# A change to a kernel

A Trainium2 kernel in raw Bass. Each change is traced through the code before it is run; then its result is given, and at the end why.

## The inputs

From the reference program:

~~~python
kernel_name = 'mk_recurrent_d4_jaxref_r8_752bb3'
~~~

The reference program's inputs, by name, type and shape:

~~~text
L0_attn_query: float32 [4, 1024, 128]
L0_attn_in_proj_w: float32 [384, 128]
L0_attn_out_proj_w: float32 [128, 128]
L0_ffn_W_r: float32 [128, 128]
L0_ffn_W_k: float32 [128, 128]
L0_ffn_W_v: float32 [128, 128]
L0_ffn_mu_r: float32 [128]
L0_ffn_mu_k: float32 [128]
L1_attn_Wq: float32 [128, 128]
L1_attn_bq: float32 [128]
L1_attn_Wk: float32 [128, 128]
L1_attn_bk: float32 [128]
L1_attn_Wv: float32 [128, 128]
L1_attn_bv: float32 [128]
L1_attn_Wo: float32 [128, 128]
L1_attn_bo: float32 [128]
L1_ffn_Wg: float32 [128, 8]
L1_ffn_bg: float32 [8]
L1_ffn_W1: float32 [8, 128, 256]
L1_ffn_b1: float32 [8, 256]
L1_ffn_W2: float32 [8, 256, 128]
L1_ffn_b2: float32 [8, 128]
L2_attn_Wq: float32 [128, 128]
L2_attn_bq: float32 [128]
L2_attn_Wk: float32 [128, 128]
L2_attn_bk: float32 [128]
L2_attn_Wv: float32 [128, 128]
L2_attn_bv: float32 [128]
L2_attn_Wo: float32 [128, 128]
L2_attn_bo: float32 [128]
L2_attn_W1: float32 [128, 512]
L2_attn_b1: float32 [512]
L2_attn_W2: float32 [512, 128]
L2_attn_b2: float32 [128]
L2_attn_g1: float32 [128]
L2_attn_beta1: float32 [128]
L2_attn_g2: float32 [128]
L2_attn_beta2: float32 [128]
L2_ffn_gate_w: float32 [128, 8]
L2_ffn_gate_b: float32 [8]
L2_ffn_w1: float32 [8, 128, 512]
L2_ffn_b1: float32 [8, 512]
L2_ffn_w2: float32 [8, 512, 128]
L2_ffn_b2: float32 [8, 128]
L3_attn_ln_w: float32 [128]
L3_attn_ln_b: float32 [128]
L3_attn_in_proj_w: float32 [644, 128]
L3_attn_conv_w: float32 [384, 4]
L3_attn_conv_b: float32 [384]
L3_attn_dt_bias: float32 [4]
L3_attn_A_log: float32 [4]
L3_attn_Dvec: float32 [4]
L3_attn_rms_w: float32 [256]
L3_attn_out_proj_w: float32 [128, 256]
L3_ffn_wqkv: float32 [2, 128, 1536]
L3_ffn_q_scale: float32 [2, 64]
L3_ffn_k_scale: float32 [2, 64]
L3_ffn_wo: float32 [2, 512, 128]
L3_ffn_ln_g: float32 [2, 128]
L3_ffn_ln_b: float32 [2, 128]
L3_ffn_w1: float32 [2, 128, 682]
L3_ffn_b1: float32 [2, 682]
L3_ffn_w2: float32 [2, 341, 128]
L3_ffn_b2: float32 [2, 128]
~~~

## The kernel

This version passes the check below. Parts that the changes do not touch are left out, as marked.

~~~python
from contextlib import ExitStack, contextmanager
import numpy as np
import concourse.bass as bass
from concourse import mybir
F32 = mybir.dt.float32
BF16 = mybir.dt.bfloat16
U32 = mybir.dt.uint32
ALU = mybir.AluOpType
ACT = mybir.ActivationFunctionType
AX = mybir.AxisListType
B, T, C = 4, 1024, 128
P = 128
NT = T // P
HALF = 512
NH, DH = 16, 8
GH = 4
# ... lines 17 to 129 left out
def local_tables():
    D, W = 64, 64
    half = np.arange(0, D, 2)
    fr = np.arange(T)[:, None] / 10000.0 ** (half / D)[None, :]
    sc = ((half + 0.4 * D) / (1.4 * D))[None, :] ** ((np.arange(T) - T // 2) / (W // 2))[:, None]
# ... lines 135 to 148 left out
        S = {n: sems.enter_context(self.nc.semaphore(f"{kind}_{n}_{self.n}")) for n in names}
        self.stale, before = self.stale_next, self.sems_before
# ... lines 151 to 167 left out
def weave(*streams):
    heads = [[next(s, None), s] for s in streams]
    while True:
# ... lines 171 to 173 left out
        first = min(left, key=lambda h: h[0])
        first[0] = next(first[1], None)
def load_constants(net):
    nc = net.nc
    with net.phase("load", ["landed", "done"]) as (S, blk), blk as block:
        @block.sync
        def _(sp):
            for dst, src in net.loads:
                sp.dma_start(dst, src).then_inc(S["landed"], 16)
            sp.wait_ge(S["landed"], 16 * len(net.loads))
        @block.vector
        def _(dve):
            dve.wait_ge(S["landed"], 16 * len(net.loads))
# ... lines 187 to 189 left out
def layer_norm(net, src, dst_tok=None, dst_ch=None, gamma=None, beta=None, load=None, settle=None):
    nc = net.nc
    with net.phase("ln", ["landed", "stat", "var", "std", "rstd", "norm", "turned"]) as (S, blk):
# ... lines 193 to 200 left out
        with blk as block:
            @block.sync
            def _(sp):
# ... lines 204 to 206 left out
                if load is not None:
                    sp.dma_start(src[:, :, :], load).then_inc(S["landed"], 16)
            @block.vector
            def _(dve):
                if load is not None:
                    dve.wait_ge(S["landed"], 16)
# ... lines 213 to 218 left out
                nc.vector.tensor_scalar(std[:, :], mv[:, :, 1], EPS, None, ALU.add).then_inc(S["var"], 1)
# ... lines 220 to 246 left out
def attention_memory(net):
    with ExitStack() as keep:
        def kept(name, shape, dt=F32):
            return keep.enter_context(net.nc.sbuf_tensor(f"{name}_{net.n}", shape, dt))
        net.qs = [kept(f"qs{i}", [P, 2, GH, HALF], BF16) for i in range(2)]
        net.ks = [kept(f"ks{i}", [P, GH, T], BF16) for i in range(2)]
        net.prob = kept("prob", [P, PROBS, GH, HALF])
        net.vst = kept("vst", [P, 2, NT, GH, 32])
        net.mhalf = kept("mhalf", [P, 2, GH, 4, 2])
        net.mrow = kept("mrow", [P, 2, GH * 4])
        net.neg = kept("neg", [GH * 4, 2, 3, P], BF16)
        net.nrest = kept("nrest", [GH * 4, P])
        net.osb = kept("osb", [P, 2, HALF])
        net.rec = kept("rec", [P, 4, GH])
        net.small = kept("ffn_small", [P, SMALL])
        yield
PROBS = 3
SMALL = 3720
def load_stack(net, sp, g, landed):
    for r in range(3):
        for i in range(2):
            sp.dma_start(net.qs[g % 2][24 * r:24 * r + 24, i, :, :],
                         net.q_scr[GH * g:GH * g + GH, :, :, i * HALF:(i + 1) * HALF].rearrange("h a d t -> (a d) h t")).then_inc(landed, 16)
        sp.dma_start(net.ks[g % 2][24 * r:24 * r + 24, :, :],
# ... lines 271 to 277 stand in the diff
        self.land = 17.0 if rope else 12.0
        flat = net.prob[:, :, :, :].rearrange("p b h c -> p (b h c)")
        self.part = [net.qs[1][:, :, :, :].rearrange("p i h c -> p (i h c)")[:, 0:3 * T].rearrange("p (a t) -> p a t", a=3),
                     net.ks[1][:, 0:3, :]]
        self.ta = flat[:, 0:2 * T].rearrange("p (u c) -> p u c", u=4)
        self.tb = flat[:, 2 * T:3 * T].rearrange("p (u c) -> p u c", u=2)
        self.rest = net.vst[:, :, :, :, :].rearrange("p b t h d -> p (b t h d)").rearrange("p (u c) -> p u c", u=4)
    def start(self, S, pa, pb, pv):
        self.S, self.pa, self.pb, self.pv = S, pa, pb, pv
    def tensor(self, pe):
        nc, S, w = self.net.nc, self.S, self.w
        for u, (m, c) in enumerate(self.units):
            yield 0.2 + 1.8 * u
            x = self.src_ch[:, c * HALF:(c + 1) * HALF]
            if u >= 2:
                pe.wait_ge(S["value"], u - 1)
# ... lines 294 to 296 left out
            last.then_inc(S["product"], 1)
        for t in range(NT):
# ... lines 299 to 302 left out
            if t % 4 == 3:
                last.then_inc(S["vmm"], 1)
    def vector(self, dve):
        net, nc, S, bias, bias_s = self.net, self.net.nc, self.S, self.bias, self.bias_s
        ta, tb, rest = self.ta, self.tb, self.rest
        for u, (m, c) in enumerate(self.units):
            cs = slice(c * HALF, (c + 1) * HALF)
            yield 2.0 + 1.9 * u
            dve.wait_ge(S["product"], u + 1)
            if self.rope:
                bq = 0.0 if bias is None else bias["qk"[m]]
                bs = 0.0 if bias_s is None else bias_s["qk"[m]]
                if u >= 2:
                    dve.wait_ge(S["sum"], u - 1)
                nc.vector.scalar_tensor_tensor(out=tb[:, u % 2, :], in0=self.pb[u % 2], scalar=bs, in1=net.rope_sin[:, cs],
                                               op0=ALU.add, op1=ALU.mult).then_inc(S["s"], 1)
                nc.vector.scalar_tensor_tensor(out=rest[:, u, :], in0=self.pa[u % 2], scalar=bq, in1=net.rope_cos[:, cs],
                                               op0=ALU.add, op1=ALU.mult).then_inc(S["value"], 1)
                dve.wait_ge(S["s"], u + 1)
                dve.wait_ge(S["value"], u + 1)
                nc.vector.tensor_tensor(ta[:, u, :], rest[:, u, :], tb[:, u % 2, :], ALU.add).then_inc(S["sum"], 1)
            else:
                nc.vector.tensor_scalar(ta[:, u, :], self.pa[u % 2], bias["qk"[m]], None, ALU.add).then_inc(S["value"], 1)
        for i in range(2):
            yield 10.5 + i
            dve.wait_ge(S["vmm"], i + 1)
            dst = net.v_tok[:, 4 * i:4 * i + 4, :]
            src = self.pv[i].rearrange("p (t c) -> p t c", t=4)
            if bias is None:
                nc.vector.tensor_copy(dst, src).then_inc(S["vout"], 1)
            else:
                nc.vector.tensor_tensor(dst, src, bias["v"].unsqueeze(1).broadcast_to([P, 4, C]), ALU.add).then_inc(S["vout"], 1)
    def scalar(self, act):
        nc, S, part = self.net.nc, self.S, self.part
        steps = sorted([(3.5 + 1.9 * u, 0, u) for u in range(4)] + [(6.3 + 1.9 * u, 1, u) for u in range(4)])
        for at, a, u in steps:
            m, c = self.units[u]
            cs = slice(c * HALF, (c + 1) * HALF)
            yield at
            if a == 0:
                act.wait_ge(S["sum" if self.rope else "value"], u + 1)
                nc.scalar.activation(part[m][:, 0, cs], self.ta[:, u, :], ACT.Copy).then_inc(S["p1"], 1)
# ... lines 345 to 350 stand in the diff
        nc.gpsimd.memset(net.ks[0][64:96, :, :].bitcast(U32), 0x3F803F80).then_inc(S["ones"], 1)
        pool.wait_ge(S["ones"], 1)
        steps = sorted([(4.7 + 1.9 * u, 0, u) for u in range(4)] + [(7.4 + 1.9 * u, 1, u) for u in range(4)])
        for at, a, u in steps:
            m, c = self.units[u]
            cs = slice(c * HALF, (c + 1) * HALF)
            yield at
            if a == 0:
                pool.wait_ge(S["p1"], u + 1)
                nc.gpsimd.tensor_tensor(self.rest[:, u, :], self.ta[:, u, :], part[m][:, 0, cs], ALU.subtract).then_inc(S["r1"], 1)
            else:
                pool.wait_ge(S["p2"], u + 1)
                nc.gpsimd.tensor_tensor(part[m][:, 2, cs], self.rest[:, u, :], part[m][:, 1, cs], ALU.subtract).then_inc(S["p3"], 1)
        yield self.land + 6.0
        pool.wait_ge(S["k_others"], 16 * 5)
# ... lines 366 to 374 stand in the diff
        for a in range(5):
            sp.dma_start(net.k_scr[0:GH, a], part[1][first, a % 3, :]).then_inc(S["k_first"], 16)
        sp.wait_ge(S["ones"], 1)
        sp.wait_ge(S["k_first"], 16 * 5)
# ... lines 379 to 398 stand in the diff
    def __init__(self, marks):
        self.marks = marks
    def at(self, y):
        return y + sum(n for m, n in self.marks if m <= y)
    def inside(self, i, share):
        return self.marks[i][0] + sum(n for _, n in self.marks[:i]) + 0.99 * share * self.marks[i][1]
NEG = 5.0
def attention_layer(net, mode, scale, proj, ffn):
    nc = net.nc
    R = 9 * DH
# ... lines 409 to 413 left out
    def queries_of(kt):
        return {"full": (0, T), "causal": (kt * P, T), "band": (kt * P, min(kt + 3, NT) * P)}[mode]
    blocks, opens, closes = [], [], []
    for e, (g, hf) in enumerate(batches):
        opens.append(len(blocks))
        for kt in range(NT):
            lo, hi = queries_of(kt)
            q0, q1 = max(lo, hf * HALF), min(hi, (hf + 1) * HALF)
            if q0 < q1:
                blocks.append((e, kt, q0, q1))
        closes.append(len(blocks) - 1)
    pieces = []
    for b, (e, kt, q0, q1) in enumerate(blocks):
# ... lines 427 to 429 left out
    for e, (g, hf) in enumerate(batches):
        row = []
        for t in range(4 * hf, 4 * hf + 4):
            lo, hi = keys_of(t)
            for i, k0 in enumerate(range(lo, hi, HALF)):
# ... lines 435 to 437 left out
                row += [(t, k0, k1, h, n, i) for h in range(0, GH, n)]
        fills.append(row)
    fills_before = [sum(len(r) for r in fills[:e]) for e in range(NB + 1)]
    def score_masks(kt, q0, q1):
        lo = queries_of(kt)[0]
# ... lines 443 to 455 left out
    def block_cost(b):
        _, kt, q0, q1 = blocks[b]
        return 4 * ((q1 - q0) / 2400 + 0.05 * len(score_masks(kt, q0, q1))) + max(0.4, (q1 - q0) * 0.00195)
# ... lines 459 to 463 left out
    max_time = [sum(map(reduce_cost, r)) + 1.4 for r in fills] + [0.0]
    pe_time = [sum(block_cost(b) for b in range(opens[e], closes[e] + 1)) + sum(map(fill_cost, fills[e + 1] if e + 1 < NB else []))
# ... lines 466 to 471 left out
    for b, (e, *_) in enumerate(blocks):
        if b == opens[e]:
            spent, whole = 0.0, sum(block_cost(x) for x in range(opens[e], closes[e] + 1))
# ... lines 475 to 512 left out
    for i, (_, kind, e, _) in enumerate(side):
        if kind == "out":
            turned[e] = i + 1
    names = ["stored", "stack0", "stack1", "neg_landed", "mx_full", "mx_used", "combined", "neg", "neg_step", "scores", "exped", "summed",
             "o_copied", "v_ready", "v_init", "init", "recip"]
    with net.phase("att", names + proj.names + ffn.names) as (S, blk):
        net.stale_next = net.stale_next + ffn.used_up
        qs, ks, prob, vst, mhalf, mrow, neg, nrest, osb, rec = (net.qs, net.ks, net.prob, net.vst, net.mhalf, net.mrow, net.neg,
# ... lines 521 to 531 left out
        def transfers(sp):
            yield -2.0
            net.clear_previous(sp)
            for e, (g, hf) in enumerate(batches):
# ... lines 536 to 541 left out
                for a in range(3):
                    sp.dma_start(qs[g % 2][R + a:R + a + 1, hf, :, :], neg[:, hf, a, :]).then_inc(S["neg_landed"], 16)
                if hf == 0 and 1 <= g and g + 1 < NG:
                    yield clock.at(begin[e]) + 0.6
                    sp.wait_ge(S["scores"], GH * (closes[e - 1] + 1))
                    load_stack(net, sp, g + 1, stack[(g + 1) % 2])
            sp.wait_ge(S["neg_landed"], 48 * NB)
        def scores(pe):
            def values(b):
                e, kt, q0, q1 = blocks[b]
# ... lines 552 to 556 left out
                pe.wait_ge(S["exped"], GH * (b + 1))
# ... lines 558 to 562 left out
            for b, (e, kt, q0, q1) in enumerate(blocks):
                g, hf = batches[e]
                for h in range(GH):
# ... lines 566 to 569 left out
                    if u == 0:
                        pe.wait_ge(S["value"], 4)
                        pe.wait_ge(S["vout"], 2)
# ... lines 573 to 585 left out
        def maxima(pe):
            for i, (at, kind, e, n) in enumerate(side):
# ... lines 588 to 594 left out
                if kind == "fill":
                    t, k0, k1, h0, heads, _ = fills[e][n]
                    w = k1 - k0
                    if hf == 0 and n == 0:
                        if g == 0:
                            pe.wait_ge(S["first"], 16 * 6)
                            pe.wait_ge(S["vmm"], 2)
                        else:
                            pe.wait_ge(stack[g % 2], stacked(g))
                    if e == 1 and n == 0:
                        pe.wait_ge(S["second"], 16 * 3)
# ... lines 606 to 613 left out
                elif kind == "max":
                    pe.wait_ge(S["combined"], e + 1)
                    nc.tensor.transpose(bank[0:GH * 4, 0:P], mrow[:, hf, :], net.ident).then_inc(S["mx_full"], 1)
# ... lines 617 to 621 left out
        def exponentials(act):
            for b, (e, kt, q0, q1) in enumerate(blocks):
                for h in range(GH):
# ... lines 625 to 627 left out
                    if u == 0:
                        act.wait_ge(S["p3"], 4)
# ... lines 630 to 642 left out
        def reductions(dve):
# ... lines 644 to 646 left out
            small = outs = 0
            for i, (at, kind, e, n) in enumerate(side):
# ... lines 649 to 651 left out
                if kind == "fill":
                    t, k0, k1, h0, heads, part = fills[e][n]
# ... lines 654 to 659 left out
                elif kind == "max":
# ... lines 661 to 668 left out
                    dve.wait_ge(S["neg_step"], small + 1)
                    nc.vector.scalar_tensor_tensor(out=nrest[:, :], in0=m, scalar=-1.0, in1=neg[:, hf, 0, :],
                                                   op0=ALU.mult, op1=ALU.subtract).then_inc(S["neg_step"], 1)
                    dve.wait_ge(S["neg_step"], small + 2)
                    nc.vector.tensor_copy(neg[:, hf, 1, :], nrest[:, :]).then_inc(S["neg_step"], 1)
                    dve.wait_ge(S["neg_step"], small + 3)
# ... lines 675 to 678 left out
                else:
# ... lines 680 to 682 left out
                    nc.vector.reciprocal(rec[:, :, :], o[:, :, :, DH]).then_inc(S["recip"], 1)
# ... lines 684 to 688 left out
        def stationary_values(pool):
            yield max(proj.land, 14.0)
            pool.wait_ge(S["p3"], 4)
            nc.gpsimd.memset(vst[:, :, :, :, :], 0.0).then_inc(S["v_init"], 1)
            pool.wait_ge(S["v_init"], 1)
            nc.gpsimd.memset(vst[:, :, :, :, DH:DH + 1].rearrange("p b t h o -> p (b t h) o"), 1.0).then_inc(S["v_init"], 1)
            pool.wait_ge(S["v_init"], 2)
            for g in range(NG):
                yield clock.at(begin[2 * g - 2] + 3.0) if g >= 2 else max(proj.land, 14.0) + 1.0
                if g == 0:
                    pool.wait_ge(S["vout"], 2)
                if g >= 2:
                    pool.wait_ge(S["summed"], closes[2 * g - 3] + 1)
                nc.gpsimd.tensor_copy(vst[:, g % 2, :, :, 0:DH],
                                      net.v_tok[:, :, g * GH * DH:(g + 1) * GH * DH].rearrange(
                                          "p t (h d) -> p t h d", h=GH)).then_inc(S["v_ready"], 1)
# ... lines 705 to 720 left out
def linear_tok(net, src_tok, w, dst_tok, bias=None, plus=None):
    nc = net.nc
    with net.phase("lin", ["turned", "ch", "product", "added"]) as (S, blk):
# ... lines 724 to 726 left out
        with blk as block:
# ... lines 728 to 731 left out
            def _(pe):
# ... lines 733 to 736 left out
                for i in range(2):
# ... lines 738 to 741 left out
                    last.then_inc(S["product"], 1)
# ... lines 743 to 748 left out
            def _(dve):
                for i in range(2):
                    dve.wait_ge(S["product"], i + 1)
# ... lines 752 to 755 left out
                    else:
                        nc.vector.tensor_tensor(d, o, bias.unsqueeze(1).broadcast_to([P, 4, C]), ALU.add).then_inc(S["added"], 1)
                if plus is not None:
                    dve.wait_ge(S["added"], 2)
                    nc.vector.tensor_tensor(dst_tok[:, :, :], dst_tok[:, :, :], plus[:, :, :], ALU.add).then_inc(S["added"], 1)
def gate_update(net, g_tok):
    nc = net.nc
    with net.phase("gate", ["silu", "product", "sum"]) as (S, blk):
        act_g = net.tmp("act_g", [P, NT, C])
        with blk as block:
# ... lines 766 to 773 left out
            def _(dve):
                for i in range(2):
                    ts = slice(4 * i, 4 * i + 4)
                    dve.wait_ge(S["silu"], i + 1)
                    nc.vector.tensor_tensor(act_g[:, ts, :], act_g[:, ts, :], net.s_tok[:, ts, :], ALU.mult).then_inc(S["product"], 1)
                    dve.wait_ge(S["product"], i + 1)
                    nc.vector.tensor_tensor(net.x_tok[:, ts, :], net.x_tok[:, ts, :], act_g[:, ts, :], ALU.add).then_inc(S["sum"], 1)
class RwkvFfn:
# ... lines 782 to 784 left out
        self.net, self.out_tok, self.used_up = net, out_tok, []
# ... lines 786 to 792 left out
        self.S = S
    def transfers(self, sp):
        net, S = self.net, self.S
# ... lines 796 to 804 left out
    def vector(self, dve):
        net, nc, S, W = self.net, self.net.nc, self.S, self.net.W
# ... lines 807 to 812 left out
        for mix, mu, done in ((self.xk, "l0_mu_k", S["mix_k"]), (self.xr, "l0_mu_r", S["mix_r"])):
            for i in range(2):
                cs = slice(i * HALF, (i + 1) * HALF)
                nc.vector.scalar_tensor_tensor(out=mix[:, cs], in0=diff[:, cs], scalar=W(mu), in1=prev[:, cs],
                                               op0=ALU.mult, op1=ALU.add).then_inc(done, 1)
        for i in range(2):
            yield 15.0 + i
            cs = slice(i * HALF, (i + 1) * HALF)
# ... lines 821 to 829 left out
        nc, S = self.net.nc, self.S
# ... lines 831 to 839 left out
        nc, S, W = self.net.nc, self.S, self.net.W
# ... lines 841 to 882 left out
        net, S, E = self.net, self.S, self.E
# ... lines 884 to 889 left out
        S = self.S
        yield 2.0
        act.wait_ge(S["ff_soft"], 3)
        self.net.nc.scalar.activation(self.lg, self.lg, ACT.Exp, scale=1.0 / temp).then_inc(S["ff_exp"], 1)
    def route_vector(self, dve, gate_b):
        net, nc, S, E = self.net, self.net.nc, self.S, self.E
# ... lines 896 to 933 left out
        self.net, self.out_tok = net, out_tok
        self.used_up = [net.early["w_experts"]]
        self.units = [(e, c) for e in range(self.E) for c in range(2)]
        cut = Cut(net.small)
# ... lines 938 to 941 left out
        cut = Cut(net.stream, 4096)
# ... lines 943 to 949 left out
        self.S, self.clock = S, clock
# ... lines 951 to 955 left out
        net, S = self.net, self.S
# ... lines 957 to 963 left out
        net, nc, S, E = self.net, self.net.nc, self.S, self.E
# ... lines 965 to 967 left out
        per = lambda a: a.broadcast_to([P, NT, E])
# ... lines 969 to 1005 left out
        nc, S = self.net.nc, self.S
# ... lines 1007 to 1018 left out
        net, nc, S, W, E = self.net, self.net.nc, self.S, self.net.W, self.E
# ... lines 1020 to 1112 left out
        self.net, self.out_tok = net, out_tok
# ... lines 1114 to 1116 left out
        cut = Cut(net.small)
# ... lines 1118 to 1137 left out
        self.S, self.clock = S, clock
# ... lines 1139 to 1145 left out
        net, S = self.net, self.S
# ... lines 1147 to 1153 left out
        net, nc, S, E, CAP = self.net, self.net.nc, self.S, self.E, self.CAP
# ... lines 1155 to 1173 left out
        net, nc, S, E, CAP = self.net, self.net.nc, self.S, self.E, self.CAP
# ... lines 1175 to 1225 left out
        nc, S, CAP, FB = self.net.nc, self.S, self.CAP, self.FB
# ... lines 1227 to 1238 left out
        net, nc, S, W, E, CAP, FB = self.net, self.net.nc, self.S, self.net.W, self.E, self.CAP, self.FB
# ... lines 1240 to 1245 left out
        nc.tensor.matmul(self.bank[:, 0, tot:2 * tot], net.K("ones"), masks, start=True, stop=True).then_inc(S["ff_cum"], 1)
# ... lines 1247 to 1298 left out
def mamba(net, tables):
    nc, W = net.nc, net.W
    H, D, N = 4, 64, 64
    DI = H * D
    blocks = [(0, 128), (128, 128), (256, N), (320, N)]
    with ExitStack() as keep:
# ... lines 1305 to 1314 left out
        with net.phase("m_proj", ["zero", "pre", "padded", "conv", "silu", "turned", "tok", "zmm", "z", "dtmm", "step", "exp", "ln", "nega"]) as (S, blk):
# ... lines 1316 to 1339 left out
            with blk as block:
# ... lines 1341 to 1347 left out
                def _(pe):
                    def pre(j):
                        c0, m = blocks[j]
# ... lines 1351 to 1398 left out
                def _(dve):
                    dve.wait_ge(S["dtmm"], 1)
                    nc.vector.tensor_tensor(u[:, :, :], pdt[:, :, :], W("l3_dtb").unsqueeze(1).broadcast_to([P, NT, H]), ALU.add).then_inc(S["step"], 1)
# ... lines 1402 to 1404 left out
                    nc.vector.tensor_scalar(v[:, :, :], e[:, :, :], 1.0, None, ALU.add).then_inc(S["step"], 1)
# ... lines 1406 to 1422 left out
                    for j, (c0, m) in enumerate(blocks):
# ... lines 1424 to 1428 left out
                        nc.vector.tensor_scalar(dst, src[:, 0:T], cw[:, 0:1], W(f"l3_cb{j}"), ALU.mult, ALU.add).then_inc(S["conv"], 1)
                        for k in range(1, 4):
                            dve.wait_ge(S["conv"], 4 * j + k)
                            nc.vector.scalar_tensor_tensor(out=dst, in0=src[:, k:k + T], scalar=cw[:, k:k + 1], in1=dst,
                                                           op0=ALU.mult, op1=ALU.add).then_inc(S["conv"], 1)
                        if j >= 1:
                            to_tok(dve, j - 1)
        with net.phase("m_decay", ["cums", "step", "exp", "state0"]) as (S, blk):
# ... lines 1437 to 1445 left out
            with blk as block:
# ... lines 1447 to 1450 left out
                def _(pe):
                    flat = da[:, :, :].rearrange("p t h -> p (t h)")
                    nc.tensor.matmul(pcum[:, 0:NT * H], net.K("tri"), flat, start=True, stop=True)
                    nc.tensor.matmul(pcum[:, NT * H:2 * NT * H], net.K("ones"), flat, start=True, stop=True).then_inc(S["cums"], 1)
# ... lines 1455 to 1476 left out
        with net.phase("m_scan", ["skip", "skipped", "gated", "sq", "rows", "diff", "decay", "gmm", "mt", "intra", "inter", "smm", "scaled", "state", "part", "y"]) as (S, blk):
            ex = net.tmp("ex", [P, 2, H, P])
            mt = net.tmp("mt", [P, 2, H, P])
            part = net.tmp("part", [P, 2, DI])
# ... lines 1481 to 1486 left out
            with blk as block:
# ... lines 1488 to 1491 left out
                def _(pool):
                    for t in range(NT):
                        nc.gpsimd.tensor_tensor(x_tok[:, t, :].rearrange("p (h d) -> p h d", h=H), x_tok[:, t, :].rearrange("p (h d) -> p h d", h=H),
                                                W("l3_dv").unsqueeze(2).broadcast_to([P, H, D]), ALU.mult).then_inc(S["skip"], 1)
                        pool.wait_ge(S["skip"], t + 1)
                        pool.wait_ge(S["y"], t + 1)
                        nc.gpsimd.tensor_tensor(y_tok[:, t, :], y_tok[:, t, :], x_tok[:, t, :], ALU.add).then_inc(S["skipped"], 1)
# ... lines 1499 to 1532 left out
                def _(act):
                    def squares(t):
                        act.wait_ge(S["gated"], t + 1)
                        if t >= 2:
                            act.wait_ge(S["sq"], t - 1)
                        nc.scalar.activation(junk[:, t % 2, :], y_tok[:, t, :], ACT.Square, accum_out=ss[:, t:t + 1]).then_inc(S["sq"], 1)
# ... lines 1539 to 1546 left out
                def _(dve):
# ... lines 1548 to 1554 left out
                    def output(t):
                        dve.wait_ge(S["inter"], t + 1)
                        nc.vector.tensor_tensor(hd(part[:, t % 2, :]), hd(py[:, t % 2, DI:2 * DI]), ecum[:, t, :].unsqueeze(2).broadcast_to([P, H, D]),
                                                ALU.mult).then_inc(S["part"], 1)
                        dve.wait_ge(S["part"], t + 1)
                        nc.vector.tensor_tensor(y_tok[:, t, :], py[:, t % 2, 0:DI], part[:, t % 2, :], ALU.add).then_inc(S["y"], 1)
                    differences(0)
                    for t in range(NT):
# ... lines 1563 to 1572 left out
                        nc.vector.tensor_tensor(hd(sdec[:, :]), hd(state[:, (t + 1) % 2, :]), etot[0:N, t, :].unsqueeze(2).broadcast_to([N, H, D]),
# ... lines 1574 to 1578 left out
                        nc.vector.tensor_tensor(state[:, t % 2, :], pn[0:N, t % 2, 0:DI], sdec[:, :], ALU.add).then_inc(S["state"], 1)
# ... lines 1580 to 1582 left out
        with net.phase("m_out", ["step", "std", "normed", "turned", "ch", "mm", "done", "tabs"]) as (S, blk):
# ... lines 1584 to 1587 left out
            with blk as block:
# ... lines 1589 to 1594 left out
                def _(dve):
# ... lines 1596 to 1600 left out
                    step(nc.vector.tensor_scalar(ss[:, :], ss[:, :], 1.0 / DI, EPS, ALU.mult, ALU.add))
# ... lines 1602 to 1606 left out
                    for i in range(2):
                        dve.wait_ge(S["mm"], i + 1)
                        nc.vector.tensor_tensor(net.s_tok[:, 4 * i:4 * i + 4, :], po[:, i, :].rearrange("p (t c) -> p t c", t=4),
                                                net.xn_tok[:, 4 * i:4 * i + 4, :], ALU.add).then_inc(S["done"], 1)
# ... lines 1611 to 1632 left out
def shift_tokens(net, src, dst):
    nc = net.nc
    HC = C // 2
    with net.phase("shift", ["mm", "low", "high"]) as (S, blk):
        ps = net.psum("ps", [P, NT, HC])
        with blk as block:
# ... lines 1639 to 1642 left out
            def _(pe):
                for t in range(NT):
                    last = nc.tensor.matmul(ps[:, t, :], net.K("shift"), src[:, t, HC:C], start=True, stop=(t == 0))
                    if t > 0:
                        last = nc.tensor.matmul(ps[:, t, :], net.K("carry"), src[:, t - 1, HC:C], start=False, stop=True)
# ... lines 1648 to 1655 left out
def local_block(net, d):
    nc, W = net.nc, net.W
    H, D = 8, 64
    IN = H * D
    WINDOW = 64
    HID = 341
    hb = [(0, 128), (128, 128), (256, 85)]
    with ExitStack() as keep:
        def kept(name, shape):
            return keep.enter_context(nc.sbuf_tensor(f"{name}{d}", shape, F32))
        v_l = kept("lv", [P, NT, IN])
        qt = kept("lqt", [P, H // 2, T])
# ... lines 1668 to 1674 stand in the diff
            sq = net.tmp("sq", [P, 2, 2, HALF])
            rk = net.tmp("rk", [P, 2, 4 * 4])
            pab = net.psum("pab", [P, 2, 2, HALF])
            pv = net.psum("pv", [P, 2, IN])
            pss = net.psum("pss", [P, HALF])
            prk = net.psum("prk", [P, HALF])
            ch = net.xn_ch
            low, high = slice(0, C // 2), slice(C // 2, C)
# ... lines 1683 to 1716 stand in the diff
                            pe.wait_ge(S["kinv"], n // 2 + 1)
                            if n >= 2:
                                pe.wait_ge(S["unit"], 2 * (n // 2))
                            for t in range(4):
                                for b in range(4):
                                    last = nc.tensor.matmul(prk[32 * b:32 * b + 32, t * P:(t + 1) * P],
                                                            rk[:, n // 2 % 2, 4 * t + b:4 * t + b + 1].broadcast_to([P, 32]), net.ident,
                                                            start=True, stop=True)
                            last.then_inc(S["spread"], 1)
# ... lines 1726 to 1729 left out
                    pe.wait_ge(S["first"], 1)
                    for n, (m, g, i) in enumerate(pairs):
                        if n == 0 or i != pairs[n - 1][2]:
                            pe.wait_ge(S["ch_lo"], i + 1)
                            pe.wait_ge(S["ch_hi"], i + 1)
                        if n >= 2:
                            pe.wait_ge(S["prod"], 4 * (n - 1))
                            pe.wait_ge(S["sq"], 2 * (n - 1))
                        for s in range(2):
                            c0 = m * IN + (2 * g + s) * P
                            last = nc.tensor.matmul(pab[:, n % 2, s, :], W(f"l3_wqkv{d}")[:, c0:c0 + P], ch[:, i * HALF:(i + 1) * HALF],
# ... lines 1741 to 1747 left out
                        nc.tensor.matmul(pv[:, n % 2, :], ch[:, n * P:(n + 1) * P], W(f"l3_wqkv{d}")[:, 2 * IN:3 * IN], start=True,
                                         stop=True).then_inc(S["vmm"], 1)
                        if n >= 1:
                            sums(n - 1)
                        if n >= 2:
                            spread(n - 2)
                    spread(NT - 2)
                    sums(NT - 1)
                @block.scalar
                def _(act):
                    def norms(n):
                        if pairs[n][0] == 1:
                            act.wait_ge(S["sums"], n + 1)
                            if n >= 4:
                                act.wait_ge(S["spread"], n // 2 - 1)
                            nc.scalar.activation(rk[:, n // 2 % 2, :], pss[:, ksum:ksum + 16], ACT.Sqrt).then_inc(S["kstd"], 1)
                    for i in range(2):
                        act.wait_ge(S["turned"], i + 1)
                        nc.scalar.activation(ch[low, i * HALF:(i + 1) * HALF], pv[low, i, :], ACT.Copy).then_inc(S["ch_lo"], 1)
                    for n in range(NT):
                        act.wait_ge(S["qkmm"], n + 1)
                        if n >= 2:
                            act.wait_ge(S["sums"], n - 1)
                        for s in range(2):
                            nc.scalar.activation(sq[:, n % 2, s, :], pab[:, n % 2, s, :], ACT.Square).then_inc(S["sq"], 1)
                        if n >= 1:
# ... lines 1774 to 1781 stand in the diff
                        if pairs[n][0] == 1:
                            r = rk[:, n // 2 % 2, :]
                            dve.wait_ge(S["kstd"], n // 2 + 1)
                            nc.vector.tensor_scalar(r, r, 1e-12, None, ALU.max).then_inc(S["clamp"], 1)
                            dve.wait_ge(S["clamp"], n // 2 + 1)
                            nc.vector.reciprocal(r, r).then_inc(S["kinv"], 1)
                    def units(n):
                        if pairs[n][0] == 1:
                            dve.wait_ge(S["spread"], n // 2 + 1)
                            for s in range(2):
                                dve.wait_ge(S["rot"], 2 * n + s + 1)
                                nc.vector.tensor_tensor(o[:, n % 4, s, :], prk[:, :], o[:, n % 4, s, :], ALU.mult).then_inc(S["unit"], 1)
                    nc.vector.memset(ch[high, 0:1], 0.0).then_inc(S["first"], 1)
# ... lines 1795 to 1798 left out
                    for n, (m, g, i) in enumerate(pairs):
                        cos, sin = (net.tabs[:, 2 * m + k, i * HALF:(i + 1) * HALF] for k in range(2))
                        dve.wait_ge(S["qkmm"], n + 1)
                        if n >= 2:
                            dve.wait_ge(S["rot"], 2 * (n - 1))
                        if n >= 4:
                            dve.wait_ge(placed[n % 4], 128)
                        for s in range(2):
                            dve.wait_ge(S["sq"], 2 * n + s + 1)
# ... lines 1808 to 1810 left out
                                                               op1=ALU.mult).then_inc(S["prod"], 1)
                        if n >= 1:
                            inverses(n - 1)
                        if n >= 2:
                            units(n - 2)
                    units(NT - 2)
                    dve.wait_ge(S["qstd"], 1)
                    nc.vector.tensor_scalar(rq[:, :], rq[:, :], 1e-12, None, ALU.max).then_inc(S["small"], 1)
                    dve.wait_ge(S["small"], 1)
                    nc.vector.reciprocal(rq[:, :], rq[:, :]).then_inc(S["small"], 1)
# ... lines 1821 to 1826 stand in the diff
                                                    (ALU.subtract, ALU.add)[s]).then_inc(S["rot"], 1)
        with net.phase("l_att", ["zero", "s", "raw", "max", "exp", "exped", "tp", "copied", "o", "inv", "norm"]) as (S, blk):
            o_tok = kept("lo", [P, NT, IN])
            nm = net.tmp("nm", [P, 2, 4])
            pr = net.tmp("pr", [P, 2, 4, 2 * P])
            den = net.tmp("den", [P, 2, H])
            inv = net.tmp("inv", [P, H])
            ptr = net.tmp("ptr", [P, 2, 2, 2 * P])
            ps = net.psum("ps", [P, 2, 4, 2 * P])
# ... lines 1836 to 1840 left out
            def normalise(dve, t):
# ... lines 1842 to 1847 left out
                nc.vector.tensor_tensor(o_tok[:, t, :].rearrange("p (h d) -> p h d", h=H), po[:, t % 2, :].rearrange("p (h d) -> p h d", h=H),
                                        inv[:, :].unsqueeze(2).broadcast_to([P, H, D]), ALU.mult).then_inc(S["norm"], 1)
            with blk as block:
# ... lines 1851 to 1854 left out
                def _(pe):
                    def scores(u):
# ... lines 1857 to 1864 left out
                        for i in range(4):
                            h = 4 * g + i
                            b0 = D * (h % 2)
                            last = nc.tensor.matmul(ps[:, u % 2, at(i), lo:2 * P], qt[b0:b0 + D, h // 2, t * P:(t + 1) * P],
                                                    kt[b0:b0 + D, h // 2, k0:(t + 1) * P], start=False, stop=(i >= 2))
                        last.then_inc(S["s"], 1)
                    def turn(w):
                        u, half = divmod(w, 2)
# ... lines 1873 to 1880 left out
                    def weigh(w):
                        u, half = divmod(w, 2)
# ... lines 1883 to 1886 left out
                        first = 1 if t == 0 else 0
                        for c in range(2):
                            h = 4 * g + 2 * c + half
                            for s in range(first, 2):
                                last = nc.tensor.matmul(po[:, t % 2, h * D:(h + 1) * D], ptr[:, w % 2, c, s * P:(s + 1) * P],
                                                        v_l[:, t - 1 + s, h * D:(h + 1) * D], start=(s == first), stop=(s == 1))
# ... lines 1893 to 1904 left out
                def _(act):
                    for u, (t, g) in enumerate(units):
# ... lines 1907 to 1918 left out
                def _(dve):
# ... lines 1920 to 1929 left out
                    for u, (t, g) in enumerate(units):
# ... lines 1931 to 1941 left out
        with net.phase("l_wo", ["turned", "ch", "mm", "sum"]) as (S, blk):
# ... lines 1943 to 1945 left out
            with blk as block:
# ... lines 1947 to 1950 left out
                def _(pe):
# ... lines 1952 to 1958 left out
                    for t in range(NT):
# ... lines 1960 to 1962 left out
                        if t >= 2:
                            pe.wait_ge(S["sum"], t - 1)
# ... lines 1965 to 1976 left out
                def _(dve):
                    for t in range(NT):
                        dve.wait_ge(S["mm"], t + 1)
                        nc.vector.tensor_tensor(net.xn_tok[:, t, :], po[:, t % 2, 0:C], net.xn_tok[:, t, :], ALU.add).then_inc(S["sum"], 1)
    shift_tokens(net, net.xn_tok, net.ctx_tok)
    layer_norm(net, net.ctx_tok, None, net.in_ch, gamma=W(f"l3_lg{d}"), beta=W(f"l3_lb{d}"))
    units = [(c, j) for c in range(2) for j in range(3)]
    with net.phase("l_ffn", ["mm", "gelu", "hid", "outp", "biased", "sum"]) as (S, blk):
# ... lines 1985 to 1989 left out
        with blk as block:
# ... lines 1991 to 1994 left out
            def _(pe):
                for u, (c, j) in enumerate(units):
                    c0, m = hb[j]
# ... lines 1998 to 2001 left out
                    nc.tensor.matmul(pa[0:m, u % 2, :], W(f"l3_w1{d}")[:, c0:c0 + m], x, start=True, stop=True).then_inc(S["mm"], 1)
# ... lines 2003 to 2010 left out
            def _(act):
                for u, (c, j) in enumerate(units):
                    c0, m = hb[j]
# ... lines 2014 to 2018 left out
            def _(dve):
                nc.vector.tensor_tensor(net.xn_tok[:, :, :], net.xn_tok[:, :, :], W(f"l3_b2{d}").unsqueeze(1).broadcast_to([P, NT, C]),
                                        ALU.add).then_inc(S["biased"], 1)
                for u, (c, j) in enumerate(units):
                    c0, m = hb[j]
                    dve.wait_ge(S["gelu"], u + 1)
                    dve.wait_ge(S["mm"], u + 1)
                    nc.vector.scalar_tensor_tensor(out=h[0:m, j, c * HALF:(c + 1) * HALF], in0=pa[0:m, u % 2, :], scalar=W(f"l3_b1a{d}", 3, j)[0:m, :],
                                                   in1=gg[0:m, u % 2, :], op0=ALU.add, op1=ALU.mult).then_inc(S["hid"], 1)
                dve.wait_ge(S["biased"], 1)
                for c in range(2):
                    dve.wait_ge(S["outp"], c + 1)
                    nc.vector.tensor_tensor(net.xn_tok[:, 4 * c:4 * c + 4, :], po[:, c, :].rearrange("p (t c) -> p t c", t=4),
                                            net.xn_tok[:, 4 * c:4 * c + 4, :], ALU.add).then_inc(S["sum"], 1)
LAYERS = 4
def build(nc, x, out, packs, streams, consts, const_where, local):
    ctx = ExitStack()
    with ctx:
        net = Net(nc, ctx)
        resident = [net.sbuf(f"w{i}", [P, p.shape[1]]) for i, (p, _) in enumerate(packs)]
        net.streams = streams
        net.stream = net.sbuf("stream", [P, max(p.shape[1] for p, _ in streams)])
# ... lines 2041 to 2049 left out
        def K(name):
            o, n, r = const_where[name]
            return table[0:r, o:o + n]
        net.W, net.K = W, K
        net.loads = [(table[:, :], consts)] + [(b[:, :], p) for b, (p, _) in zip(resident, packs)]
        net.ident, net.rope_cos, net.rope_sin = K("ident"), K("rope_cos"), K("rope_sin")
        net.casts = []
# ... lines 2057 to 2061 left out
        net.ident_bf = exact_bf16("ident")
        net.later_qk, net.later_kq = exact_bf16("later_qk"), exact_bf16("later_kq")
        net.band_qk, net.band_kq = exact_bf16("band_qk"), exact_bf16("band_kq")
        net.local_qk = exact_bf16("local_qk")
        net.x_tok = net.sbuf("x_tok", [P, NT, C])
        net.xn_tok = net.sbuf("xn_tok", [P, NT, C])
        net.s_tok = net.sbuf("s_tok", [P, NT, C])
        net.g_tok = net.sbuf("g_tok", [P, NT, C])
        net.ctx_tok = net.sbuf("ctx_tok", [P, NT, C])
        net.v_tok = net.sbuf("v_tok", [P, NT, C])
        net.top = net.sbuf("top", [P, NT, 8])
        net.top_i = net.sbuf("top_i", [P, NT, 8])
        net.count = net.sbuf("count", [P, 8])
        net.xn_ch = net.sbuf("xn_ch", [P, T])
        net.in_ch = net.sbuf("in_ch", [P, T])
        net.q_scr = nc.dram_tensor("q_scr", [NH, 3, DH, T], BF16, kind="Internal").ap()
        net.k_scr = nc.dram_tensor("k_scr", [NH, 5, DH, T], BF16, kind="Internal").ap()
        net.y_scr = nc.dram_tensor("y_scr", [T, C], F32, kind="Internal").ap()
# ... lines 2080 to 2129 left out
def kernel(**inputs):
# ... lines 2131 to 2134 left out
    def feed(name, a):
        arrays[name] = np.ascontiguousarray(a)
        return nc.dram_tensor(name, arrays[name].shape, mybir.dt.from_np(arrays[name].dtype), kind="ExternalInput").ap()
# ... lines 2138 to 2153 left out
~~~

## The check

Each version is built for the chip and then run in the instruction-level simulator with its race detector on. The run must end, and the outputs must be finite and agree with the reference within bounds. A version can fail by a data race, a semaphore race, a deadlock, NaN or inf, wrong values, a read of memory that it has not written, or a refusal by the build. The simulator fills memory that was never written with NaN and refuses most reads of bytes that still belong to an earlier tile.

## Change 1, to the kernel above

~~~diff
--- before.py
+++ after.py
@@ -271,7 +271,7 @@
                      net.k_scr[GH * g:GH * g + GH, r:r + 3].rearrange("h a d t -> (a d) h t")).then_inc(landed, 16)
 STACKED = 16 * (6 + 3)
 class Projection:
-    names = ["product", "s", "value", "sum", "p1", "r1", "p2", "p3", "vmm", "vout", "ones", "k_first", "q_first", "first", "second", "k_others", "ones1"]
+    names = ["product", "s", "value", "sum", "p1", "r1", "p2", "p3", "vmm", "vout", "ones", "k_first", "q_first", "q_second", "first", "second", "k_others", "ones1"]
     def __init__(self, net, src_ch, w, bias=None, bias_s=None, rope=False):
         self.net, self.src_ch, self.w, self.bias, self.bias_s, self.rope = net, src_ch, w, bias, bias_s, rope
         self.units = [(m, c) for m in (1, 0) for c in range(2)]
@@ -345,6 +345,8 @@
             else:
                 act.wait_ge(S["r1"], u + 1)
                 nc.scalar.activation(part[m][:, 1, cs], self.rest[:, u, :], ACT.Copy).then_inc(S["p2"], 1)
+        yield 12.2
+        self.queries(act, 0)
     def gpsimd(self, pool):
         net, nc, S, part = self.net, self.net.nc, self.S, self.part
         yield -1.0
@@ -366,9 +368,20 @@
         pool.wait_ge(S["v_ready"], 2)
         nc.gpsimd.memset(net.ks[1][64:96, :, :].bitcast(U32), 0x3F803F80).then_inc(S["ones1"], 1)
         pool.wait_ge(S["ones1"], 1)
+    def queries(self, queue, i):
+        net, S = self.net, self.S
+        cs = slice(i * HALF, (i + 1) * HALF)
+        stored, landed = S[("q_first", "q_second")[i]], S[("first", "second")[i]]
+        queue.wait_ge(S["p3"], 3 + i)
+        for a in range(3):
+            queue.dma_start(net.q_scr[0:GH, a, :, cs], self.part[0][0:GH * DH, a, cs]).then_inc(stored, 16)
+        queue.wait_ge(stored, 48)
+        for r in range(3):
+            queue.dma_start(net.qs[0][24 * r:24 * r + 24, i, :, :],
+                            net.q_scr[0:GH, :, :, cs].rearrange("h a d t -> (a d) h t")).then_inc(landed, 16)
     def transfers(self, sp):
         net, S, part = self.net, self.S, self.part
-        ks, qs = net.ks[0], net.qs[0]
+        ks = net.ks[0]
         first, others = slice(0, GH * DH), slice(GH * DH, C)
         yield -1.0
         sp.wait_ge(S["p3"], 2)
@@ -379,20 +392,13 @@
         for r in range(3):
             sp.dma_start(ks[24 * r:24 * r + 24, :, :],
                          net.k_scr[0:GH, r:r + 3].rearrange("h a d t -> (a d) h t")).then_inc(S["first"], 16)
-        for i in range(2):
-            cs = slice(i * HALF, (i + 1) * HALF)
-            sp.wait_ge(S["p3"], 3 + i)
-            for a in range(3):
-                sp.dma_start(net.q_scr[0:GH, a, :, cs], part[0][first, a, cs]).then_inc(S["q_first"], 16)
-            sp.wait_ge(S["q_first"], 48 * (i + 1))
-            for r in range(3):
-                sp.dma_start(qs[24 * r:24 * r + 24, i, :, :],
-                             net.q_scr[0:GH, :, :, cs].rearrange("h a d t -> (a d) h t")).then_inc(S[("first", "second")[i]], 16)
+        self.queries(sp, 1)
         for a in range(5):
             sp.dma_start(net.k_scr[GH:NH, a], part[1][others, a % 3, :]).then_inc(S["k_others"], 16)
         for a in range(3):
             sp.dma_start(net.q_scr[GH:NH, a], part[0][others, a, :]).then_inc(S["stored"], 16)
         sp.wait_ge(S["stored"], 16 * 3)
+        sp.wait_ge(S["q_first"], 48)
         sp.wait_ge(S["ones1"], 1)
         load_stack(net, sp, 1, S["stack1"])
 class Clock:
@@ -1668,7 +1674,7 @@
         kt = kept("lkt", [P, H // 2, T])
         rq = kept("lrq", [P, NT * H])
         with net.phase("l_qkv", ["turned", "first", "ch_lo", "ch_hi", "qkmm", "vmm", "sq", "v", "sums", "kstd", "qstd", "prod", "rot", "clamp",
-                                 "kinv", "spread", "unit", "placed0", "placed1", "placed2", "placed3", "small"]) as (S, blk):
+                                 "kinv", "spread", "unit", "placed0", "placed1", "placed2", "placed3", "small", "both"]) as (S, blk):
             pairs = [(m, g, i) for i in range(2) for g in range(2) for m in (1, 0)]
             o = net.tmp("o", [P, 4, 2, HALF])
             x = net.tmp("x", [P, 2, 2, HALF])
@@ -1683,34 +1689,37 @@
             placed = [S[f"placed{k}"] for k in range(4)]
             scale = [W(f"l3_qs{d}"), W(f"l3_ks{d}")]
             ksum = NT * H
+            def finished(queue, n, s):
+                if pairs[n][0] == 1:
+                    queue.wait_ge(S["unit"], 2 * (n // 2) + s + 1)
+                else:
+                    queue.wait_ge(S["rot"], 2 * n + s + 1)
+            def place(queue, n, s, b):
+                m, g, i = pairs[n]
+                e, j = divmod(b, 2)
+                queue.dma_start((qt, kt)[m][D * e + 32 * s:D * e + 32 * s + 32, 2 * g + j, i * HALF:(i + 1) * HALF],
+                                o[32 * b:32 * b + 32, n % 4, s, :]).then_inc(placed[n % 4], 16)
             with blk as block:
                 @block.sync
                 def _(sp):
                     net.clear_previous(sp)
-                    for n, (m, g, i) in enumerate(pairs):
-                        for s in range(2):
-                            if m == 1:
-                                sp.wait_ge(S["unit"], 2 * (n // 2) + s + 1)
-                            else:
-                                sp.wait_ge(S["rot"], 2 * n + s + 1)
-                            for b in range(4):
-                                e, j = divmod(b, 2)
-                                sp.dma_start((qt, kt)[m][D * e + 32 * s:D * e + 32 * s + 32, 2 * g + j, i * HALF:(i + 1) * HALF],
-                                             o[32 * b:32 * b + 32, n % 4, s, :]).then_inc(placed[n % 4], 16)
+                    for n in range(NT):
+                        finished(sp, n, 0)
+                        for b in range(4):
+                            place(sp, n, 0, b)
                     for k in range(4):
                         sp.wait_ge(placed[k], 128 * 2)
                 @block.tensor
                 def _(pe):
                     def sums(n):
                         m, g, i = pairs[n]
-                        pe.wait_ge(S["sq"], 2 * n + 2)
+                        pe.wait_ge(S["both"], n + 1)
                         if n >= 1:
                             pe.wait_ge(S["kstd"], (n + 1) // 2)
                         for t in range(4):
                             c0 = ksum + 4 * t if m == 1 else (4 * i + t) * H + 4 * g
-                            for s in range(2):
-                                last = nc.tensor.matmul(pss[:, c0:c0 + 4], sq[:, n % 2, s, t * P:(t + 1) * P], net.K("ones32")[:, 0:P:32],
-                                                        start=(s == 0), stop=(s == 1))
+                            last = nc.tensor.matmul(pss[:, c0:c0 + 4], sq[:, n % 2, 0, t * P:(t + 1) * P], net.K("ones32")[:, 0:P:32],
+                                                    start=True, stop=True)
                         last.then_inc(S["sums"], 1)
                     def spread(n):
                         if pairs[n][0] == 1:
@@ -1774,8 +1783,16 @@
                             norms(n - 1)
                         act.wait_ge(S["vmm"], n + 1)
                         nc.scalar.activation(v_l[:, n, :], pv[:, n % 2, :], ACT.Copy).then_inc(S["v"], 1)
+                        if n >= 2:
+                            finished(act, n - 2, 1)
+                            for b in range(4):
+                                place(act, n - 2, 1, b)
                     act.wait_ge(S["sums"], NT)
                     nc.scalar.activation(rq[:, :], pss[:, 0:NT * H], ACT.Sqrt).then_inc(S["qstd"], 1)
+                    for n in (NT - 2, NT - 1):
+                        finished(act, n, 1)
+                        for b in range(4):
+                            place(act, n, 1, b)
                 @block.vector
                 def _(dve):
                     def inverses(n):
@@ -1821,6 +1838,8 @@
                 @block.gpsimd
                 def _(pool):
                     for n in range(NT):
+                        pool.wait_ge(S["sq"], 2 * n + 2)
+                        nc.gpsimd.tensor_tensor(sq[:, n % 2, 0, :], sq[:, n % 2, 0, :], sq[:, n % 2, 1, :], ALU.add).then_inc(S["both"], 1)
                         for s in range(2):
                             pool.wait_ge(S["prod"], 4 * n + s + 3)
                             nc.gpsimd.tensor_tensor(o[:, n % 4, s, :], o[:, n % 4, s, :], x[:, n % 2, s, :],
~~~

### Trace

1. Hunks in order.
 - `Projection.names`: adds semaphore `q_second`.
 - `scalar`: after its steps, `yield 12.2`, then `self.queries(act, 0)`.
 - New `queries(queue, i)`: three stores `part[0]` → `q_scr[0:GH]` for one column half, a wait, and three loads into `qs[0]` rows 0..71, half i.
 - `transfers`: drops local `qs` and the two-half loop, calls `queries(sp, 1)`, and adds `sp.wait_ge(S["q_first"], 48)` before `load_stack(net, sp, 1, ...)`.
 - `l_qkv` names: adds `both`.
 - `finished`/`place` helpers: sync now places only s=0; scalar places s=1 with a lag of two iterations, and n=6,7 at the end.
 - `sums`: one matmul over `sq[:, n % 2, 0]`, waiting on `both`; gpsimd adds slot 1 of `sq` into slot 0.

2. Sources of `queries(act, 0)`. Units are u=0:(1,0), 1:(1,1), 2:(0,0), 3:(0,1). Half 0 of q is u=2, so `p3 >= 3+0` is the right count, and gpsimd increments `p3` in u order. Are planes 0 and 1, written by scalar itself, complete when the DMA reads them? Gpsimd waits `p1 >= 3` before its `r1` for u=2 and `p2 >= 3` before its `p3` for u=2, so `p3 >= 3` covers all three planes. For half 1, `p3 >= 4` works the same way. The DMA's ordering does not lean on scalar's program order.

3. Counts. `q_first`: 3×16 = 48, waited by scalar before its loads and by sync later. `q_second`: 48, waited by sync before its loads. The Trainium skill's page on DMA says only the full increment means landed, and one queue does not order two DMAs; both waits are for the full total, with no other increments on either semaphore. `first`: three `ks` loads from sync and three `qs` loads from scalar, 96 = `16 * 6`. Could 96 be met early by a different mix? No, 96 is the whole sum. `second`: 48 = `16 * 3`. The printed waits on both are exactly these totals.

4. Buffer reuse. `part[0]` is the first 3072 columns of `qs[1]`, and `part[1]` is `ks[1]`. `load_stack(1)` overwrites `qs[1]`. Its DMA readers are scalar's half-0 stores, sync's half-1 stores and the `stored` stores. Sync waits `q_second` inside `queries`, then `stored >= 48`, then the new `q_first >= 48`. All of these readers are covered. For `ks[1]`, `k_first` is waited by sync; `k_others` by gpsimd before the memset giving `ones1`, which sync waits on. `qs[0]` rows 0..71 do not meet the `neg` rows, which start at R = 72. `q_scr[0:GH]` halves are disjoint, and `load_stack(1)` reads heads 4..7 only.

5. Can scalar block for ever at 12.2? It needs `p3 >= 3` and its own DMAs. Scalar's last step before is a=1, u=3 at 6.3+5.7 = 12.0, so every `p1` and `p2` is already in program order ahead. Could an exponential be woven before 12.2 and wait on scores that need `first`? `land` is 12.0 without rope, and `max_time` adds at least 1.4 before scores of a batch. The exact yield of `exponentials` is left out (lines 625 to 627); it also waits `p3 >= 4`. The printed timing puts it after 12.2, though that stays the least visible place. Sync's new wait on `q_first` depends only on this scalar chain, so no cycle appears there.
 `queries` has no `yield`, so it runs as a plain call on both queues. `qs` is used in `transfers` only in the removed loop, and `first` and `others` are still defined.

6. `both`. Gpsimd iteration n waits `sq >= 2n+2`, so both squares exist, then adds in place in SBUF, float32: an operand set GpSimd may use, with no PSUM. Matmul sums over slot 0 with `start=True, stop=True` equal the old two-matmul sum. The PSUM page of the skill says `first_mm` clears bits, not data, so earlier 4-column results in `pss` survive, and no group remains open there.
 Does scalar overwrite `sq[n % 2]` while gpsimd still reads slot 1? Scalar at n waits `sums >= n-1`, i.e. `sums(n-2)`, which itself waited `both >= n-1`. At n=2: `sums >= 1`, hence `both >= 1`. Closed. The tensor engine no longer reads slot 1 at all.

7. Placement counts. `placed[k]` receives, per n, 4 DMAs from sync and 4 from scalar: 8×16 = 128. Vector waits 128 at n>=4; could DMAs of n=4 fill the count for n=0? They need `unit >= 5` or `6`, from `units(4)`, which follows vector's own wait at n=4. For odd n, say 5, they need `rot >= 11`, behind `prod`, behind vector's wait at n=5. So 128 means n=0..3 fully landed. The closing sync wait for 256 covers both queues before the phase ends, so `qt` and `kt` are complete and no increment is left over.

8. Deadlock in `l_qkv`, scalar now waiting mid-loop. Trip n=2: scalar issues squares 5,6, copies v, then needs `unit >= 2`. `units(0)` runs in vector trip 2: it needs `sq` 5,6 (done), `rot >= 2` (gpsimd trip 0), and `spread >= 1`. `spread(0)` is in tensor trip 2 and needs `kinv >= 1`, from vector trip 1 after `kstd` 1 by scalar trip 1. Before it, `sums(1)` needs `both >= 2`: gpsimd trip 1, after trip 0's `prod` 4. None needs scalar trip 3.
 Trip n=3: needs `sums >= 2` and, for `norms(2)`, `sums >= 3`: tensor trip 3, `both >= 3`, gpsimd trip 2 after `rot` of trip 1, which needs `prod` 8 from vector trip 1. Then `finished(1,1)` needs `rot >= 4`. Met.

9. Trip n=4: vector first waits `placed[0] >= 128`; scalar issued n=0, s=1 in trip 2, and sync the rest. Scalar needs `unit >= 4` from `units(2)`: `spread >= 2` from tensor trip 4, `kinv` 2 from vector trip 3, `kstd` 2 from scalar trip 3. Met.
 Vector trip 7 needs `placed[3]`: scalar issues n=3, s=1 in trip 5 on `rot >= 8`. Last trip: scalar's `finished(5,1)` needs `rot >= 12`, gpsimd trip 5. Then `sums >= 8`: `sums(7)` needs `both` 8 (gpsimd trip 7 start, after `prod` 28) and `kstd` 4 from scalar trip 7. `spread(6)` precedes it and needs `kinv` 4, from vector's `inverses(6)` in trip 7. Vector's `qstd` wait comes after `units(6)`, and scalar gives `qstd` before waiting `unit >= 8`. `rot >= 16` follows from gpsimd trip 7. No cycle.

10. Data of `place`. For even n, `unit` count 2·(n//2)+s+1 matches two units per even n; for odd n `rot` is 2n+s+1. Scalar's DMAs read `o[:, n % 4, 1]`, overwritten only at n+4 behind `placed`. Destinations for s=0 and s=1 are different 32-partition bands of `qt`/`kt`.

11. Weighing. No race, miscount or cycle is found. The riskiest access is scalar's store out of `part[0]` against sync's later overwrite of `qs[1]`; `sp.wait_ge(S["q_first"], 48)` closes it. What remains is the unseen weave time of the first exponential. The version is expected to pass.

Verdict before the run: it passes the check (chance of passing: 87 in 100).

### Result

The version passed the check. It also gave the right result on a Trainium2 chip.

## Why change 1 passed

A near version failed with a data race:

~~~text
RaceCondition: Single-core race (core 0)
WRITE(qs1_2) without proper synchronization with prior op READ(qs1_2) that updates att_q_first_3 to 16, but this WRITE only waited on att_q_first_3 >= 0. Both are SDMA packets (numbered per (queue, engine) ring, over the whole run, in the order their producers registered them): prior is packets on HWDGE queue of Activation (qActDynamicHW) engines 0,1,2,3 (#0 on engine 0); current is packets on HWDGE queue of SP (qSPDynamicHW) engines 0,1,2,3,4,5,6,7,8,9,10,11 (#27 on engine 0): different DMA queues, and nothing but a waited semaphore orders packets across queues. Remedy: wait the earlier DMA's [cut]
[cut]
~~~

From that version to this one:

~~~diff
--- before.py
+++ after.py
@@ -399,4 +399,5 @@
             sp.dma_start(net.q_scr[GH:NH, a], part[0][others, a, :]).then_inc(S["stored"], 16)
         sp.wait_ge(S["stored"], 16 * 3)
+        sp.wait_ge(S["q_first"], 48)
         sp.wait_ge(S["ones1"], 1)
         load_stack(net, sp, 1, S["stack1"])
~~~

The easiest place to break was the reuse of `qs[1]`. `self.part[0]` is a view of `net.qs[1]`, and the change moves the half-0 stores that read it, `queue.dma_start(net.q_scr[0:GH, a, :, cs], self.part[0][0:GH * DH, a, cs])`, from the sync queue to the scalar queue. Sync later overwrites the same bytes through `load_stack(net, sp, 1, S["stack1"])`. Before the change sync itself waited `q_first` at `48 * (i + 1)`; after it, scalar's wait inside `queries` holds only scalar, and sync's own call waits `q_second`.

The line that restores the order is `sp.wait_ge(S["q_first"], 48)`, three stores of 16 each. The near version lacks only that line. Its message names a read of `qs1_2` on the Activation queue that takes `att_q_first_3` to 16, the first store, and a write on the SP queue that waited only for `>= 0`.

The rule is in the message, "nothing but a waited semaphore orders packets across queues", and the skill page on DMA agrees: the full completion count, waited by the issuing engine, is the ordering available. The other stores that read `qs[1]` are held by `q_second` and `stored`; those that read `ks[1]`, which the same `load_stack` overwrites, by `k_first` and, through `ones1`, `k_others`. The chip's right result was reported separately.

The trace in hindsight. The forecast was right. Step 4 decided it: it identified `part[0]` with `qs[1]`, and step 11 named the `q_first` wait as the closing line, which the near version's message confirms. Step 5 rested on left-out lines: the yield of `exponentials` is not printed, so the place of scalar's `queries` before the first exponential was inferred from `land` and `max_time`. The pass settles that doubt for this build: no deadlock arose there. Recounted: `first` is 3 + 3 loads, 96; `placed` is 8 × 16 = 128 per n and 256 over two n.

To carry over. When DMAs that read a buffer move to another engine's queue, check that the queue which later overwrites that buffer itself waits, directly or through a chain, for their full completion count.
